# A change to a kernel

A Trainium2 kernel in Tile for eight cores. Each change is traced through the code before it is run; then its result is given, and at the end why.

## The inputs

From the reference program:

~~~python
kernel_name = 'mk_macaron_d1_jaxref_r8_d07b52'
~~~

The reference program's inputs, by name, type and shape, before any split over the cores:

~~~text
L0_attn_x: bfloat16 [4, 1024, 128]
L0_attn_w_qkv: bfloat16 [128, 384]
L0_attn_w_proj: bfloat16 [128, 128]
L0_ffn_router_w: bfloat16 [128, 14]
L0_ffn_rms_w: bfloat16 [14, 128]
L0_ffn_w1: bfloat16 [14, 128, 256]
L0_ffn_w2: bfloat16 [14, 256, 128]
L0_ffn_rms_w_s: bfloat16 [2, 128]
L0_ffn_w1_s: bfloat16 [2, 128, 256]
L0_ffn_w2_s: bfloat16 [2, 256, 128]
~~~

## The kernel

This version passes the check below. Parts that the changes do not touch are left out, as marked.

~~~python
import math
import ml_dtypes
import numpy as np
import concourse.bass as bass
from concourse import mybir
from concourse.libnrt import PhysicalAddress, get_dma_mask_from_physical, logical_to_physical_core_id
F32 = mybir.dt.float32
BF16 = mybir.dt.bfloat16
U32 = mybir.dt.uint32
ACT = mybir.ActivationFunctionType
ALU = mybir.AluOpType
AX = mybir.AxisListType
EPS = 1e-5
RMS_EPS = 1.1920929e-07
GATE_EPS = 1e-9
NODE = 128
CHIP = 8
H, DH = 16, 8
FAR = -1024.0
EXP_RANGE = 82.0
SHIFT = -3.0
SCALE = DH ** -0.5
def input_shard_spec():
    return {"L0_attn_x": (("core_a", "core_b"), None, None)}
def _bf(a):
    return np.asarray(a, np.float32).astype(ml_dtypes.bfloat16)
def _split3(v):
    v = np.asarray(v, np.float64)
    hi = _bf(v).astype(np.float64)
    mid = _bf(v - hi).astype(np.float64)
    lo = _bf(v - hi - mid).astype(np.float64)
    return hi, mid, lo
def _tables():
    plain = np.array([2.0 ** (-0.5 * (i + 1)) for i in range(H)])
    hi, mid, lo = _split3(plain / SCALE)
# ... lines 36 to 42 left out
    for par in range(2):
# ... lines 44 to 63 left out
    for g in range(4):
        for r in range(4):
            h = 4 * g + r
            for j in range(2):
                sc[32 * r + 8 + 3 * j, g] = hi[h]
                sc[32 * r + 9 + 3 * j, g] = mid[h]
                sc[32 * r + 10 + 3 * j, g] = lo[h]
            sc[32 * r + 14, 4 + g] = -hi[h]
            sc[32 * r + 15, 4 + g] = SHIFT / SCALE
    kc = kc.reshape(2, 128, 1024)
    qc = qc[:, :, None, :] + sc[None, :, 0:4, None]
    lim = ((EXP_RANGE - 6.0 * plain) / (SCALE * 128 * 1.03)) ** 2
    gt = np.zeros((128, 130), np.float32)
    gt[:, 0:128] = np.kron(np.eye(16), np.ones((8, 8)))
    gt[:, 128] = np.repeat(lim ** 8, 8)
    gt[:, 129] = 1.0
    return kc, qc, mk, sc, tk, tq, gt, plain
def kernel(tc, ins, outs):
    nc = tc.nc
    x_in = ins["L0_attn_x"]
    out = outs[0]
    kc_np, qc_np, mk_np, sc_np, tk_np, tq_np, gt_np, slopes = _tables()
    kc_d = nc.inline_tensor(_bf(kc_np), name="kc_tab")
    qc_d = nc.inline_tensor(_bf(qc_np), name="qc_tab")
    mk_d = nc.inline_tensor(_bf(mk_np), name="mk_tab")
    idf_d = nc.inline_tensor(np.eye(128, dtype=np.float32), name="idf_tab")
    idb_d = nc.inline_tensor(_bf(np.eye(128)), name="idb_tab")
    sc_d = nc.inline_tensor(sc_np, name="sc_tab")
    tk_d = nc.inline_tensor(tk_np, name="tk_tab")
    tq_d = nc.inline_tensor(tq_np, name="tq_tab")
    gt_d = nc.inline_tensor(gt_np, name="gt_tab")
    misc_np = np.zeros((128, 24), np.float32)
    misc_np[:, 0:14] = np.arange(14)[None, :]
    misc_np[:, 16:20] = -0.5
    misc_d = nc.inline_tensor(misc_np, name="misc_tab")
    par = nc.sync.partition_id() % 2
    with (
        tc.sbuf_pool(name="const", bufs=1) as cp,
        tc.sbuf_pool(name="big", bufs=1) as bp,
        tc.sbuf_pool(name="work", bufs=2) as wp,
        tc.sbuf_pool(name="abuf", bufs=14) as ap_,
# ... lines 105 to 107 left out
    ):
        class Bank:
            def __init__(self, tag, offset, bufs):
                self.kw = dict(tag=tag, offset=offset, bufs=bufs)
            def tile(self, shape, dtype, name):
                return ps.tile(shape, dtype, name=name, **self.kw)
        pz = Bank("z", 0, 2)
        pS = Bank("S", 0, 3)
        pSa = [Bank("S%d" % i, 4096 * i, 1) for i in range(3)]
        pye = Bank("ye", 8192, 2)
        pacc = Bank("acc", 12288, 1)
        pm = Bank("m", 14336, 1)
        tl = cp.tile([128, 8], F32, name="tl")
        nc.vector.memset(tl[:], 0.0)
        nc.scalar.activation(tl[:], tl[:], ACT.Silu)
        warm = cp.tile([128, 512], BF16, name="warm")
        nc.vector.memset(warm[:], 0.0)
        vaug = bp.tile([128, 8, 16, 32], BF16, name="vaug")
        nc.gpsimd.memset(vaug[:], 1.0)
        obuf = bp.tile([128, 4, 4, 2, 128], BF16, name="obuf")
        nc.vector.memset(obuf[:], 0.0)
        xt = bp.tile([128, 4, 128], BF16, name="xt")
        xv = x_in[0].rearrange("(t p two) d -> two p t d", two=2, p=128)
        nc.sync.dma_start(xt[:], xv[bass.ds(par, 1)].squeeze(0))
        rms_b = cp.tile([16, 128], BF16, name="rms_b")
        nc.scalar.dma_start(rms_b[0:2, :], ins["L0_ffn_rms_w_s"][:])
        nc.scalar.dma_start(rms_b[2:16, :], ins["L0_ffn_rms_w"][:])
        idb = cp.tile([128, 128], BF16, name="idb")
        nc.scalar.dma_start(idb[:], idb_d[:])
        misc = cp.tile([128, 24], F32, name="misc")
        nc.sync.dma_start(misc[:], misc_d[:])
        w1 = bp.tile([128, 16, 256], BF16, name="w1")
        w2 = bp.tile([128, 16, 2, 128], BF16, name="w2")
        nc.scalar.dma_start(w1[:, 0:2], ins["L0_ffn_w1_s"][:].rearrange("e d f -> d e f"))
        nc.sync.dma_start(w1[:, 2:6], ins["L0_ffn_w1"][0:4].rearrange("e d f -> d e f"))
        idf = cp.tile([128, 128], F32, name="idf")
        nc.scalar.dma_start(idf[:], idf_d[:])
        rw_b = cp.tile([128, 14], BF16, name="rw_b")
        nc.scalar.dma_start(rw_b[:], ins["L0_ffn_router_w"][:])
        for a, b in ((4, 10), (10, 14)):
            nc.sync.dma_start(w1[:, 2 + a:2 + b], ins["L0_ffn_w1"][a:b].rearrange("e d f -> d e f"))
        nc.scalar.dma_start(w2[:, 0:2], ins["L0_ffn_w2_s"][:].rearrange("e (p c) d -> p e c d", c=2))
        for a, b in ((0, 4), (4, 10), (10, 14)):
            nc.sync.dma_start(w2[:, 2 + a:2 + b], ins["L0_ffn_w2"][a:b].rearrange("e (p c) d -> p e c d", c=2))
        wqkv = bp.tile([128, 3, 4, 4, 8], BF16, name="wqkv")
        nc.sync.dma_start(wqkv[:], ins["L0_attn_w_qkv"][:].rearrange("d (t g r k) -> d t g r k", t=3, g=4, r=4))
        qc = bp.tile([128, 4, 512], BF16, name="qc")
        nc.sync.dma_start(qc[:], qc_d[:][bass.ds(par, 1)].squeeze(0))
        kc = bp.tile([128, 2, 512], BF16, name="kc")
        nc.sync.dma_start(kc[:], kc_d[:].rearrange("two p (s n) -> two p s n", s=2)[bass.ds(par, 1)].squeeze(0))
        sc = cp.tile([128, 8], F32, name="sc")
        nc.sync.dma_start(sc[:], sc_d[:])
        gtab = cp.tile([128, 130], F32, name="gtab")
        nc.sync.dma_start(gtab[:], gt_d[:])
        mk = cp.tile([128, 64], BF16, name="mk")
        nc.sync.dma_start(mk[:], mk_d[:][bass.ds(par, 1)].squeeze(0))
        wpj = bp.tile([128, 128], BF16, name="wpj")
        nc.sync.dma_start(wpj[:], ins["L0_attn_w_proj"][:])
        def warmup(n):
            for _ in range(n):
                wz = pz.tile([128, 2, 512], F32, name="wz")
                nc.tensor.matmul(wz[:, 0], warm[:, 0:128], warm[:], start=True, stop=True)
        rmsT = cp.tile([128, 16], F32, name="rmsT")
        w1s = bp.tile([128, 16, 256], BF16, name="w1s")
        wqa = bp.tile([128, 2, 4, 4, 32], BF16, name="wqa")
        hown = bp.tile([128, 2, 256], BF16, name="hown")
        hpeer = bp.tile([128, 2, 256], BF16, name="hpeer")
        kaug = bp.tile([128, 4, 2, 512], BF16, name="kaug")
        qaug = bp.tile([128, 4, 512], BF16, name="qaug")
        x1 = bp.tile([128, 4, 128], F32, name="x1")
        x2 = bp.tile([128, 4, 128], F32, name="x2")
        def prep_w1(e, eng):
            eng.tensor_scalar(w1s[:, e], w1[:, e], rmsT[:, e:e + 1], None, ALU.mult)
        def ln_stats(src, n):
            mv = wp.tile([128, n, 2], F32, name="mv%d" % n)
            st = wp.tile([128, n, 6], F32, name="st%d" % n)
            for t in range(n):
                nc.vector.bn_stats(st[:, t], src[:, t])
            for t in range(n):
                nc.vector.bn_aggr(mv[:, t], st[:, t])
            return mv
        class Pre:
            pass
        def g_norm(p, src, n):
            mv = ln_stats(src, n)
            ab = wp.tile([128, 2, n], F32, name="ab%d" % n)
            nc.vector.tensor_scalar(ab[:, 1], mv[:, :, 1], 1.0 + RMS_EPS, RMS_EPS * EPS, ALU.mult, ALU.add)
            pw = wp.tile([128, 2, n], F32, name="pw%d" % n)
            nc.gpsimd.tensor_tensor(pw[:, 1], ab[:, 1], misc[:, 16:16 + n], ALU.pow)
            nc.vector.tensor_scalar(ab[:, 0], mv[:, :, 1], EPS, None, ALU.add)
            nc.gpsimd.tensor_tensor(pw[:, 0], ab[:, 0], misc[:, 16:16 + n], ALU.pow)
            yield
            xs = wp.tile([128, n, 128], F32, name="xs%d" % n)
            for t in range(n):
                nc.vector.tensor_scalar(xs[:, t], src[:, t], mv[:, t, 0:1], pw[:, 1, t:t + 1], ALU.subtract, ALU.mult)
            yield
            tp = pm.tile([128, n, 128], F32, name="tp%d" % n)
            for t in range(n):
                nc.tensor.transpose(tp[:, t], xs[:, t], idf[:])
                if n == 4:
                    warmup(1)
            if n == 4:
                warmup(2)
            h16 = wp.tile([128, 128 * n], BF16, name="h16_%d" % n)
            p.h16 = [h16[:, 256 * i:256 * i + 256] for i in range(n // 2)]
            tpf = tp[:].rearrange("p t n -> p (t n)")
            for i in range(n // 2):
                nc.vector.tensor_copy(p.h16[i], tpf[:, 256 * i:256 * i + 256])
            p.n = n
            p.hi = h16
            p.lo = wp.tile([128, 128 * n], BF16, name="lo%d" % n)
            nc.vector.tensor_tensor(p.lo[:], tpf, h16[:], ALU.subtract)
            p.ir = wp.tile([128, n], F32, name="ir%d" % n)
            nc.vector.tensor_tensor(p.ir[:], pw[:, 0], ab[:, 1], ALU.mult)
            nc.vector.tensor_tensor(p.ir[:], p.ir[:], pw[:, 1], ALU.mult)
        def g_gates(p):
            n = p.n
            W = lambda shape, dt, name: wp.tile(shape, dt, name="%s_%d" % (name, n))
            lp = pm.tile([128, n, 14], F32, name="lp%d" % n)
            for t in range(n):
                nc.tensor.matmul(lp[:, t], p.hi[:, 128 * t:128 * t + 128], rw_b[:], start=True, stop=False)
                nc.tensor.matmul(lp[:, t], p.lo[:, 128 * t:128 * t + 128], rw_b[:], start=False, stop=True)
            lg = W([128, n, 14], F32, "lg")
            nc.vector.tensor_tensor(lg[:], lp[:], p.ir[:].unsqueeze(2).to_broadcast([128, n, 14]), ALU.mult)
            m8 = W([128, n, 8], F32, "m8")
            i8 = W([128, n, 8], U32, "i8")
            for t in range(n):
                nc.vector.max(m8[:, t], lg[:, t])
            ee = W([128, n, 2, 14], F32, "ee")
            d = W([128, n, 14], F32, "d")
            nc.vector.tensor_tensor(d[:], lg[:], m8[:, :, 0:1].to_broadcast([128, n, 14]), ALU.subtract)
            for t in range(n):
                nc.vector.max_index(i8[:, t], m8[:, t], lg[:, t])
            yield
            th = W([128, n, 14], F32, "th")
            nc.scalar.activation(th[:], d[:], ACT.Tanh, scale=0.5)
            idx = W([128, n, 2], F32, "idx")
            nc.vector.tensor_copy(idx[:], i8[:, :, 0:2])
            io = misc[:, 0:14].unsqueeze(1).to_broadcast([128, n, 14])
            o1 = W([128, n, 14], F32, "o1")
            o2 = W([128, n, 14], F32, "o2")
            nc.vector.tensor_tensor(o1[:], io, idx[:, :, 0:1].to_broadcast([128, n, 14]), ALU.is_equal)
            nc.vector.tensor_tensor(o2[:], io, idx[:, :, 1:2].to_broadcast([128, n, 14]), ALU.is_equal)
            yield
            nc.vector.tensor_scalar(th[:], th[:], -1.0, 1.0, ALU.mult, ALU.add)
            nc.vector.tensor_tensor(o1[:], o1[:], o2[:], ALU.add)
            rc = W([128, n, 14], F32, "rc")
            nc.vector.reciprocal(rc[:], th[:])
            nc.vector.tensor_scalar(ee[:, :, 0], rc[:], 2.0, -1.0, ALU.mult, ALU.add)
            nc.vector.tensor_tensor(ee[:, :, 1], ee[:, :, 0], o1[:], ALU.mult)
            yield
            sm = W([128, n, 2], F32, "sm")
            nc.vector.tensor_reduce(sm[:], ee[:], AX.X, ALU.add)
            dn = W([128, n], F32, "dn")
            nc.vector.scalar_tensor_tensor(dn[:], sm[:, :, 0], GATE_EPS, sm[:, :, 1], ALU.mult, ALU.add)
            nc.vector.reciprocal(dn[:], dn[:])
            p.gt = W([128, n, 16], F32, "gt")
            nc.vector.memset(p.gt[:, :, 0:2], 0.5)
            nc.vector.scalar_tensor_tensor(p.gt[:, :, 2:16], ee[:, :, 1], 0.5, dn[:].unsqueeze(2).to_broadcast([128, n, 14]), ALU.mult, ALU.mult)
        def run(*gens):
            for g in gens:
                for _ in g:
                    pass
        def u_z(k, h16):
            z = pz.tile([128, 2, 2, 256], F32, name="z")
            for e in range(2):
                for c in range(2):
                    nc.tensor.matmul(z[:, e, c], w1s[:, 2 * k + e, c::2], h16, start=True, stop=True)
            a = ap_.tile([128, 2, 2, 256], BF16, name="a")
            nc.scalar.activation(a[:], z[:], ACT.Silu)
            return a
        def u_ye(k, a):
            ye = pye.tile([128, 2, 2, 128], F32, name="ye")
            for t in range(2):
                for e in range(2):
                    for c in range(2):
                        nc.tensor.matmul(
                            ye[:, t, e], a[:, e, c, 128 * t:128 * t + 128], w2[:, 2 * k + e, c],
                            start=(t == 0 and e == 0 and c == 0), stop=(c == 1), skip_group_check=True,
                        )
            return ye
        class Ffn:
            def __init__(self, s, y, xin, dst, pooled):
                self.s, self.y, self.xin, self.dst, self.pooled = s, y, xin, dst, pooled
                self.late = []
                self.first = s == 0
                self.c = xin if not pooled else None
                self.acc = None
            def prod(self, k, ye, gt):
                gv = gt[:, :, 2 * k:2 * k + 2].unsqueeze(3).to_broadcast([128, 2, 2, 128])
                if k in self.pooled:
                    pr = gp_.tile([128, 2, 2, 128], F32, name="prf")
                    nc.vector.tensor_tensor(pr[:], ye[:], gv, ALU.mult)
                    if self.acc is None:
                        self.acc = pr
                    else:
                        nc.gpsimd.tensor_tensor(self.acc[:], self.acc[:], pr[:], ALU.add)
                    if k == self.pooled[-1]:
                        self.c = wp.tile([128, 2, 128], F32, name="cpool")
                        nc.gpsimd.tensor_tensor(self.c[:], self.acc[:, :, 0], self.xin, ALU.add)
                        nc.gpsimd.tensor_tensor(self.c[:], self.c[:], self.acc[:, :, 1], ALU.add)
                else:
                    pr = gp_.tile([128, 2, 2, 128], BF16, name="prb")
                    nc.vector.tensor_tensor(pr[:], ye[:], gv, ALU.mult)
                    self.late.append((k, pr))
            def accum(self):
                for k, pr in self.late:
                    for e in range(2):
                        nc.tensor.matmul(self.y, idb[:], pr[:, :, e], start=self.first, stop=True, skip_group_check=True)
                        self.first = False
                self.late = []
            def fold(self):
                self.accum()
                nc.vector.tensor_tensor(self.dst, self.y, self.c if not self.pooled else self.c[:], ALU.add)
        def g_attn_h(s):
            mv = ln_stats(x1[:, 2 * s:2 * s + 2], 2)
            va = wp.tile([128, 2], F32, name="va")
            nc.vector.tensor_scalar(va[:], mv[:, :, 1], EPS, None, ALU.add)
            rs = wp.tile([128, 2], F32, name="rs")
            nc.gpsimd.tensor_tensor(rs[:], va[:], misc[:, 16:18], ALU.pow)
            yield
            hn = wp.tile([128, 2, 128], BF16, name="hn")
            for t in range(2):
                nc.vector.tensor_scalar(hn[:, t], x1[:, 2 * s + t], mv[:, t, 0:1], rs[:, t:t + 1], ALU.subtract, ALU.mult)
            yield
            tp = pm.tile([128, 256], BF16, name="tpb")
            for t in range(2):
                nc.tensor.transpose(tp[:, 128 * t:128 * t + 128], hn[:, t], idb[:])
            nc.vector.tensor_copy(hown[:, s], tp[:])
        def phys(logical):
            return logical_to_physical_core_id(logical, 0, trn_type="TRN2")
        def engines(src, dst, n, skip=0):
            free = get_dma_mask_from_physical(src, dst)
            got = [e for e in range(16) if free >> e & 1][skip:skip + n]
            assert len(got) == n, (src, dst, free)
            return sum(1 << e for e in got)
        def send_peer(cc, s):
            for arm in tc.SwitchCoreId([mybir.EngineType.Pool], n=NODE):
                me = arm.pa.phys
                base = arm.logical - arm.logical % CHIP
                peer = phys(base + ((arm.logical % CHIP) ^ 1))
                pa = PhysicalAddress.from_phys(peer)
                cc.remote_dma(
                    hpeer[:, s], hown[:, s], remote_sem=cc.sems[s], pid=pa.pnc, routing_id=pa.rid,
                    dma_engine_mask=engines(me, peer, 8),
                )
            cc.wait_inc(cc.sems[s], 8, acquire=[hpeer[:, s]])
        def send_root(cc, s, fin):
            for arm in tc.SwitchCoreId([mybir.EngineType.Pool], n=NODE):
                me = arm.pa.phys
                rank = arm.logical % CHIP
                root = phys(arm.logical - rank)
                pa = PhysicalAddress.from_phys(root)
                for t in range(2):
                    cc.remote_dma(
                        obuf[:, 2 * s + t, rank // 2, rank % 2], fin[:, t], remote_sem=cc.sems[2 + s], pid=pa.pnc, routing_id=pa.rid,
                        dma_engine_mask=engines(me, root, 4, 4 * t),
                    )
                if rank == 0:
                    cc.wait_inc(cc.sems[2 + s], 64, acquire=[obuf[:, 2 * s:2 * s + 2]])
        def ho(s):
            return hown[:, s].rearrange("p (a n) -> p a n", a=4)
        def hp(s):
            return hpeer[:, s].rearrange("p (a n) -> p a n", a=4)
        def do_q(s, g):
            qp = pm.tile([128, 256], F32, name="qp")
            nc.tensor.matmul(qp[:], wqa[:, 0, g].rearrange("d r k -> d (r k)"), hown[:, s], start=True, stop=True)
            nc.vector.tensor_tensor(qaug[:, g, 256 * s:256 * s + 256], qp[:], qc[:, g, 256 * s:256 * s + 256], ALU.add)
        def put_k(kp, s, g, last):
            wk = wqa[:, 1, g].rearrange("d r k -> d (r k)")
            nc.tensor.matmul(kp[:, :, 0], wk, ho(s), start=True, stop=last, skip_group_check=True)
            nc.tensor.matmul(kp[:, :, 1], wk, hp(s), start=False, stop=last, skip_group_check=True)
        def do_k(s, g):
            kp = pm.tile([128, 4, 2, 64], F32, name="kp")
            put_k(kp[:], s, g, True)
            nc.vector.scalar_tensor_tensor(
                kaug[:, g, s], kp[:].rearrange("p a b n -> p (a b n)"), sc[:, 4 + g:5 + g], kc[:, s], ALU.add, ALU.add)
        def do_v(s):
            wv = wqkv[:, 2].rearrange("d g r k -> d (g r k)")
            vp = pm.tile([128, 4, 16, 8], F32, name="vp")
            for i, hx in enumerate((ho(s), hp(s))):
                for b in range(4):
                    nc.tensor.matmul(vp[64 * i:64 * i + 64, b].rearrange("p h k -> p (h k)"), hx[:, b], wv, start=True, stop=True, tile_position=(0, 64 * i))
            nc.vector.tensor_copy(vaug[:, 4 * s:4 * s + 4, :, 0:8].rearrange("p b h k -> p (b h) k"), vp[:].rearrange("p b h k -> p (b h) k"))
        def s_units(s, gs):
            b = 4 * s
            units = []
            for g in gs:
                if s:
                    units.append((512, [(g, 0, 0, 256, 0), (g, 1, 0, 256, 256)], False))
                    units.append((512, [(g, 2, 0, 256, 0), (g, 3, 0, 256, 256)], False))
                units.append((512, [
                    (g, b, 0, 64, 192), (g, b + 1, 64, 64, 128), (g, b + 2, 128, 64, 64), (g, b + 3, 192, 64, 0),
                    (g, b, 64, 192, 256), (g, b + 2, 192, 64, 448)], True))
            units.append((256, [(gs[0], b + 1, 128, 128, 0), (gs[1], b + 1, 128, 128, 128)], False))
            return units
        def pv_pieces(pieces, masked):
            if not masked:
                return pieces
            g, kb, q0, w, o = pieces[0]
            return [(g, kb, 0, 256, o)] + pieces[1:4] + pieces[5:]
        def attention(done):
# ... lines 410 to 418 left out
            def pv(item):
                s, gs, n, tot, (wid, pieces, masked), P = item
                if (s, gs[0]) not in accs:
                    pair = pacc.tile([128, 2, 256], F32, name="acc")
# ... lines 423 to 432 left out
                if n == tot - 1:
                    for g in gs:
                        ab = wp.tile([128, 256], BF16, name="accs%d" % g)
                        nc.vector.tensor_copy(ab[:], accs[(s, g)])
                        done[(s, g)] = ab
            for i, (s, gs, n, tot, u) in enumerate(units):
                wid, pieces, masked = u
                S = []
                for j in range(2):
                    S.append(pSa[j if i < 3 else (2 * i + j + 2) % 3].tile([128, 2, 512], F32, name="S"))
# ... lines 443 to 452 left out
                P = [pp_.tile([128, 2, 512], BF16, name="P") for _ in range(2)]
# ... lines 454 to 464 left out
        def g_out(s, done):
            tp = pm.tile([128, 2, 16, 32], BF16, name="otp")
            for t in range(2):
                for g in range(4):
                    nc.tensor.transpose(tp[:, t, 4 * g:4 * g + 4].rearrange("p r k -> p (r k)"), done[(s, g)][:, 128 * t:128 * t + 128], idb[:])
            rec = wp.tile([128, 2, 16, 1], F32, name="rec")
            nc.vector.reciprocal(rec[:], tp[:, :, :, 8:9])
            o_ = wp.tile([128, 2, 16, 8], BF16, name="o_")
            nc.vector.tensor_tensor(o_[:], tp[:, :, :, 0:8], rec[:].to_broadcast([128, 2, 16, 8]), ALU.mult)
            os_ = [o_[:, 0], o_[:, 1]]
            yield
            tq = pm.tile([128, 2, 128], BF16, name="tq")
            for t in range(2):
                nc.tensor.transpose(tq[:, t], os_[t].rearrange("p h k -> p (h k)"), idb[:])
            oT = wp.tile([128, 2, 128], BF16, name="oT")
            nc.vector.tensor_copy(oT[:], tq[:])
            yield
            pp = pm.tile([128, 2, 128], F32, name="pp")
            for t in range(2):
                nc.tensor.matmul(pp[:, t], oT[:, t], wpj[:], start=True, stop=True)
            nc.vector.tensor_tensor(x2[:, 2 * s:2 * s + 2], pp[:], x1[:, 2 * s:2 * s + 2], ALU.add)
            yield
        flag = cp.tile([1, 1], mybir.dt.int32, name="flag")
        def g_guard():
# ... lines 489 to 492 left out
            pg = pm.tile([128, 3, 128], F32, name="pg")
            for j, w in enumerate((wq, wk, wv)):
                nc.tensor.matmul(pg[:, j], w, w, start=True, stop=True)
            gb = wp.tile([128, 3, 128], BF16, name="gb")
            nc.vector.tensor_tensor(gb[:], pg[:], blk.unsqueeze(1).to_broadcast([128, 3, 128]), ALU.mult)
            yield
            top = wp.tile([128, 1], F32, name="top")
            nc.vector.tensor_reduce(top[:], gb[:].rearrange("p a b -> p (a b)"), AX.X, ALU.max, apply_absolute_value=True)
            cur = None
            for lvl in range(3):
                pa = pm.tile([128, 2, 128], F32, name="pa")
# ... lines 504 to 509 left out
                cur = wp.tile([128, 2, 128], BF16 if lvl < 2 else F32, name="gp%d" % lvl)
                nc.scalar.copy(cur[:], pa[:])
                yield
            pr = wp.tile([128, 128], F32, name="gpr")
            nc.vector.tensor_tensor(pr[:], cur[:, 0], cur[:, 1], ALU.mult)
            rs_ = wp.tile([128, 1], F32, name="grs")
            nc.vector.tensor_reduce(rs_[:], pr[:], AX.X, ALU.add)
            yield
            ph = pm.tile([128, 1], F32, name="ph")
            nc.tensor.matmul(ph[:], blk, rs_[:], start=True, stop=True)
            b1 = wp.tile([128, 1], F32, name="gb1")
            nc.vector.tensor_scalar(b1[:], ph[:], gtab[:, 128:129], None, ALU.is_gt)
            bad = wp.tile([128, 1], F32, name="gbad")
            nc.vector.scalar_tensor_tensor(bad[:], top[:], 16.0, b1[:], ALU.is_ge, ALU.add)
            yield
            pf = pm.tile([1, 1], F32, name="pf")
            nc.tensor.matmul(pf[:], bad[:], gtab[:, 129:130], start=True, stop=True)
            nc.vector.tensor_copy(flag[:], pf[:])
        def slow_attention():
            tkb = bp.tile([128, 1024], F32, name="tkb")
            nc.sync.dma_start(tkb[:], tk_d[:][bass.ds(par, 1)].squeeze(0).partition_broadcast(128))
            tqb = bp.tile([128, 4], F32, name="tqb")
            nc.sync.dma_start(tqb[:], tq_d[:][bass.ds(par, 1)].squeeze(0))
            far = bp.tile([128, 4, 1024], BF16, name="far")
# ... lines 534 to 537 left out
            osl = bp.tile([128, 4, 16, 8], BF16, name="osl")
            for g in range(4):
                qf = bp.tile([128, 512], F32, name="qf")
                kf = bp.tile([128, 2, 512], F32, name="kf")
                for s in range(2):
                    qp = pm.tile([128, 256], F32, name="qp")
                    nc.tensor.matmul(qp[:], wqa[:, 0, g].rearrange("d r k -> d (r k)"), hown[:, s], start=True, stop=True)
                    nc.vector.tensor_copy(qf[:, 256 * s:256 * s + 256], qp[:])
                    kp = pm.tile([128, 4, 2, 64], F32, name="kp")
                    put_k(kp[:], s, g, True)
                    nc.vector.tensor_copy(kf[:, s], kp[:].rearrange("p a b n -> p (a b n)"))
                for r in range(4):
                    h = 4 * g + r
                    for t in range(4):
                        nk = 256 * (t + 1)
                        S = pS.tile([128, 2, 512], F32, name="S")
# ... lines 554 to 558 left out
                        fb = wp.tile([128, 1024], F32, name="fb")
# ... lines 560 to 562 left out
                        nm = wp.tile([128, 1], F32, name="nm")
                        nc.vector.tensor_reduce(nm[:], fb[:, 0:nk], AX.X, ALU.max, negate=True)
                        pf_ = wp.tile([128, 1024], BF16, name="pfb")
                        nc.scalar.activation(pf_[:, 0:nk], fb[:, 0:nk], ACT.Exp, bias=nm[:])
                        acc = pacc.tile([128, 32], F32, name="acc")
                        for kb in range(2 * t + 2):
                            pt = pm.tile([128, 128], BF16, name="pt")
                            nc.tensor.transpose(pt[:], pf_[:, 128 * kb:128 * kb + 128], idb[:])
                            pts = wp.tile([128, 128], BF16, name="pts")
                            nc.vector.tensor_copy(pts[:], pt[:])
                            nc.tensor.matmul(acc[:], pts[:], vaug[:, kb, h], start=(kb == 0), stop=(kb == 2 * t + 1))
                        rc_ = wp.tile([128, 1], F32, name="rcs")
                        nc.vector.reciprocal(rc_[:], acc[:, 8:9])
                        nc.vector.tensor_scalar(osl[:, t, h], acc[:, 0:8], rc_[:], None, ALU.mult)
            for t in range(4):
                tq_ = pm.tile([128, 128], BF16, name="tq")
                nc.tensor.transpose(tq_[:], osl[:, t].rearrange("p h k -> p (h k)"), idb[:])
                oT = wp.tile([128, 128], BF16, name="oTs")
                nc.vector.tensor_copy(oT[:], tq_[:])
                pp = pm.tile([128, 128], F32, name="pp")
                nc.tensor.matmul(pp[:], oT[:], wpj[:], start=True, stop=True)
                nc.vector.tensor_tensor(x2[:, t], pp[:], x1[:, t], ALU.add)
        def chain(*gens):
            for g in gens:
                yield from g
        ov = out[:].rearrange("b (t p q) d -> p t b (q d)", t=4, q=2)
        ENG = {mybir.EngineType.Activation, mybir.EngineType.PE, mybir.EngineType.DVE, mybir.EngineType.Pool}
        with tc.collective(
            replica_groups=[list(range(8))], shared_outs=[hpeer[:], obuf[:]], sems=4,
        ) as cc:
            p = Pre()
            seq = [(s, k) for s in range(2) for k in range(8)]
            with tc.manual_schedule(engines=ENG):
                warmup(8)
                rmp = pm.tile([128, 16], BF16, name="rmp")
                nc.tensor.transpose(rmp[:], rms_b[:], idb[0:16, 0:16])
                warmup(5)
                nc.vector.tensor_copy(rmsT[:], rmp[:])
                for e in range(4):
                    nc.scalar.activation(w1s[:, e], w1[:, e], ACT.Copy, scale=rmsT[:, e:e + 1])
                nn = g_norm(p, xt, 4)
                next(nn)
                warmup(6)
                prep_w1(4, nc.vector)
                prep_w1(5, nc.vector)
                run(nn)
                a = []
                def z_next():
                    s, k = seq[len(a)]
                    a.append(u_z(k, p.h16[s]))
                z_next()
                gg = g_gates(p)
                next(gg)
                z_next()
                prep_w1(6, nc.vector)
                prep_w1(7, nc.vector)
                for e in range(8, 16):
                    prep_w1(e, nc.gpsimd)
                nc.gpsimd.memset(wqa[:], 0.0)
                for t in range(2):
                    nc.gpsimd.tensor_copy(wqa[:, t, :, :, 0:8], wqkv[:, t])
                z_next()
                run(gg)
                for _ in range(4):
                    z_next()
                ye = {}
                yt = pacc.tile([128, 2, 2, 128], F32, name="y")
                F = [Ffn(s, yt[:, s], xt[:, 2 * s:2 * s + 2], x1[:, 2 * s:2 * s + 2], (1, 2, 3)) for s in range(2)]
                def do_ye(n):
                    ye[n] = u_ye(seq[n][1], a[n])
                LATE = (6, 7)
                upto = (8, 9, 9, 10, 10, 11, 11, 12, 13, 14, 15, 16)
                def step(n):
                    if n + 1 < 8 + LATE[0] and n + 1 not in ye:
                        do_ye(n + 1)
                    s, k = seq[n]
                    F[s].accum()
                    F[s].prod(k, ye[n], p.gt[:, 2 * s:2 * s + 2])
                    while len(a) < (upto[n] if n < 12 else 16):
                        z_next()
                        if len(a) == 16:
                            nc.scalar.activation(tl[:], a[15][:, 0, 0, 0:8], ACT.Exp)
                    if 2 <= n <= 7 or n in (11, 12):
                        next(guard, None)
                do_ye(0)
                guard = g_guard()
# ... lines 649 to 651 left out
                hA = g_attn_h(0)
                next(hA)
                step(9)
                next(hA)
                step(10)
                run(hA)
            send_peer(cc, 0)
            with tc.manual_schedule(engines=ENG):
                step(11)
                do_q(0, 0)
                step(12)
                run(guard)
                do_q(0, 1)
                step(13)
                do_k(0, 0)
                F[1].fold()
            fin = [wp.tile([128, 2, 128], BF16, name="fin") for _ in range(2)]
            def ffn2(P2, a2, f):
                ys = []
                def f_z():
                    s, k = seq[len(a2)]
                    a2.append(u_z(k, P2[s].h16[0]))
                yt2 = pacc.tile([128, 2, 2, 128], F32, name="y")
                F2 = [Ffn(s, yt2[:, s], x2[:, 2 * s:2 * s + 2], fin[s][:], (1, 2, 3)) for s in range(2)]
                def f_ye(n):
                    ys.append((n, u_ye(seq[n][1], a2[n])))
                def f_prod():
                    n, ye_ = ys.pop(0)
                    s, k = seq[n]
                    F2[s].accum()
                    F2[s].prod(k, ye_, P2[s].gt)
                    if k == 7:
                        F2[s].fold()
                for n in range(16):
                    next(f, None)
                    if n + 2 == 8:
                        for _ in range(3):
                            next(f, None)
                    while len(a2) < min(16, n + 3):
                        f_z()
                    f_ye(n)
                    if len(ys) > 1:
                        f_prod()
                f_prod()
            def late_ffn():
                y = pacc.tile([128, 2, 128], F32, name="yl")
                G = Ffn(0, y[:], x1[:, 2:4], x1[:, 2:4], ())
                for k in LATE:
                    ye_ = u_ye(k, a[8 + k])
                    G.accum()
                    G.prod(k, ye_, p.gt[:, 2:4])
                    yield
                G.fold()
            def fast():
                p0, p1 = Pre(), Pre()
                done = {}
                a2 = []
                att = attention(done)
                with tc.manual_schedule(engines=ENG):
                    L = late_ffn()
                    for i in att:
                        if i == 0:
                            do_k(0, 1)
                            do_q(0, 2)
                            next(L)
                        elif i == 2:
                            do_k(0, 2)
                            next(L)
                        elif i == 3:
                            do_v(0)
                        elif i == 4:
                            do_q(0, 3)
                            run(L)
                        elif i == 5:
                            hB = g_attn_h(1)
                            next(hB)
                        elif i == 6:
                            do_k(0, 3)
                            next(hB)
                        elif i == 7:
                            run(hB)
                            break
                send_peer(cc, 1)
                with tc.manual_schedule(engines=ENG):
                    f = None
                    for i in att:
                        if i in QH:
                            do_q(1, QH.index(i))
                        elif i == VH:
                            do_v(1)
                        elif i in KH:
                            do_k(1, KH.index(i))
                        if i == 18:
                            f = chain(g_out(0, done), g_norm(p0, x2[:, 0:2], 2), g_gates(p0))
                        elif i < 0:
                            if not a2:
                                nc.scalar.activation(tl[:], tl[:], ACT.Silu)
                            run(f)
                            s, k = seq[len(a2)]
                            a2.append(u_z(k, p0.h16[0]))
                        if f:
                            next(f, None)
                    f = chain(g_out(1, done), g_norm(p1, x2[:, 2:4], 2), g_gates(p1))
                    ffn2((p0, p1), a2, f)
            def slow():
                L = late_ffn()
                run(L)
                run(g_attn_h(1))
                send_peer(cc, 1)
                slow_attention()
                p0, p1 = Pre(), Pre()
                run(g_norm(p0, x2[:, 0:2], 2), g_gates(p0))
                run(g_norm(p1, x2[:, 2:4], 2), g_gates(p1))
                ffn2((p0, p1), [], iter(()))
            QH = (8, 10, 22, 24)
            VH = 14
            KH = (12, 16, 26, 28)
            unsafe = nc.values_load(flag[0:1, 0:1], min_val=0, max_val=256)
            with tc.If(unsafe == 0, preferred_fallthrough_block=True) as arms:
                fast()
            with arms.Else():
                slow()
            for s in range(2):
                send_root(cc, s, fin[s])
                for t in range(2 * s, 2 * s + 2):
                    nc.sync.dma_start(ov[:, t], obuf[:, t].rearrange("p b q d -> p b (q d)"))
~~~

## The check

Each version is built for the chip and then run in the instruction-level simulator with its race detector on. The run must end, and the outputs must be finite and agree with the reference within bounds. A version can fail by a data race, a semaphore race, a deadlock, NaN or inf, wrong values, a read of memory that it has not written, or a refusal by the build. The simulator fills memory that was never written with NaN and refuses most reads of bytes that still belong to an earlier tile. Tile gives a tile its slot at its first write; tiles of one tag take their slots in the order in which the code first writes them, while other ready work may be reordered; a deadlock over slots is found when the kernel is built.

## Change 1, to the kernel above

~~~diff
--- before.py
+++ after.py
@@ -94,9 +94,8 @@
     gt_d = nc.inline_tensor(gt_np, name="gt_tab")
     misc_np = np.zeros((128, 24), np.float32)
     misc_np[:, 0:14] = np.arange(14)[None, :]
-    misc_np[:, 16:20] = -0.5
     misc_d = nc.inline_tensor(misc_np, name="misc_tab")
-    par = nc.sync.partition_id() % 2
+    parv = nc.vector.partition_id() % 2
     with (
         tc.sbuf_pool(name="const", bufs=1) as cp,
         tc.sbuf_pool(name="big", bufs=1) as bp,
@@ -117,38 +116,41 @@
         pye = Bank("ye", 8192, 2)
         pacc = Bank("acc", 12288, 1)
         pm = Bank("m", 14336, 1)
+        xall = bp.tile([128, 4, 2, 128], BF16, name="xall")
+        nc.sync.dma_start(xall[:], x_in[0].rearrange("(t p two) d -> p t two d", two=2, p=128))
+        rms_b = cp.tile([16, 128], BF16, name="rms_b")
+        nc.scalar.dma_start(rms_b[0:2, :], ins["L0_ffn_rms_w_s"][:])
+        w1 = bp.tile([128, 16, 256], BF16, name="w1")
+        w2 = bp.tile([128, 16, 2, 128], BF16, name="w2")
+        nc.sync.dma_start(w1[:, 0:2], ins["L0_ffn_w1_s"][:].rearrange("e d f -> d e f"))
+        nc.scalar.dma_start(rms_b[2:16, :], ins["L0_ffn_rms_w"][:])
+        idb = cp.tile([128, 128], BF16, name="idb")
+        nc.scalar.dma_start(idb[:], idb_d[:])
+        nc.sync.dma_start(w1[:, 2:6], ins["L0_ffn_w1"][0:4].rearrange("e d f -> d e f"))
+        idf = cp.tile([128, 128], F32, name="idf")
+        nc.scalar.dma_start(idf[:], idf_d[:])
+        rw_b = cp.tile([128, 14], BF16, name="rw_b")
+        nc.scalar.dma_start(rw_b[:], ins["L0_ffn_router_w"][:])
+        misc = cp.tile([128, 24], F32, name="misc")
+        nc.scalar.dma_start(misc[:], misc_d[:])
         tl = cp.tile([128, 8], F32, name="tl")
         nc.vector.memset(tl[:], 0.0)
         nc.scalar.activation(tl[:], tl[:], ACT.Silu)
         warm = cp.tile([128, 512], BF16, name="warm")
         nc.vector.memset(warm[:], 0.0)
+        half = cp.tile([128, 2], F32, name="half")
+        nc.gpsimd.memset(half[:], -0.5)
         vaug = bp.tile([128, 8, 16, 32], BF16, name="vaug")
         nc.gpsimd.memset(vaug[:], 1.0)
         obuf = bp.tile([128, 4, 4, 2, 128], BF16, name="obuf")
         nc.vector.memset(obuf[:], 0.0)
         xt = bp.tile([128, 4, 128], BF16, name="xt")
-        xv = x_in[0].rearrange("(t p two) d -> two p t d", two=2, p=128)
-        nc.sync.dma_start(xt[:], xv[bass.ds(par, 1)].squeeze(0))
-        rms_b = cp.tile([16, 128], BF16, name="rms_b")
-        nc.scalar.dma_start(rms_b[0:2, :], ins["L0_ffn_rms_w_s"][:])
-        nc.scalar.dma_start(rms_b[2:16, :], ins["L0_ffn_rms_w"][:])
-        idb = cp.tile([128, 128], BF16, name="idb")
-        nc.scalar.dma_start(idb[:], idb_d[:])
-        misc = cp.tile([128, 24], F32, name="misc")
-        nc.sync.dma_start(misc[:], misc_d[:])
-        w1 = bp.tile([128, 16, 256], BF16, name="w1")
-        w2 = bp.tile([128, 16, 2, 128], BF16, name="w2")
-        nc.scalar.dma_start(w1[:, 0:2], ins["L0_ffn_w1_s"][:].rearrange("e d f -> d e f"))
-        nc.sync.dma_start(w1[:, 2:6], ins["L0_ffn_w1"][0:4].rearrange("e d f -> d e f"))
-        idf = cp.tile([128, 128], F32, name="idf")
-        nc.scalar.dma_start(idf[:], idf_d[:])
-        rw_b = cp.tile([128, 14], BF16, name="rw_b")
-        nc.scalar.dma_start(rw_b[:], ins["L0_ffn_router_w"][:])
         for a, b in ((4, 10), (10, 14)):
             nc.sync.dma_start(w1[:, 2 + a:2 + b], ins["L0_ffn_w1"][a:b].rearrange("e d f -> d e f"))
         nc.scalar.dma_start(w2[:, 0:2], ins["L0_ffn_w2_s"][:].rearrange("e (p c) d -> p e c d", c=2))
         for a, b in ((0, 4), (4, 10), (10, 14)):
             nc.sync.dma_start(w2[:, 2 + a:2 + b], ins["L0_ffn_w2"][a:b].rearrange("e (p c) d -> p e c d", c=2))
+        par = nc.sync.partition_id() % 2
         wqkv = bp.tile([128, 3, 4, 4, 8], BF16, name="wqkv")
         nc.sync.dma_start(wqkv[:], ins["L0_attn_w_qkv"][:].rearrange("d (t g r k) -> d t g r k", t=3, g=4, r=4))
         qc = bp.tile([128, 4, 512], BF16, name="qc")
@@ -193,9 +195,9 @@
             ab = wp.tile([128, 2, n], F32, name="ab%d" % n)
             nc.vector.tensor_scalar(ab[:, 1], mv[:, :, 1], 1.0 + RMS_EPS, RMS_EPS * EPS, ALU.mult, ALU.add)
             pw = wp.tile([128, 2, n], F32, name="pw%d" % n)
-            nc.gpsimd.tensor_tensor(pw[:, 1], ab[:, 1], misc[:, 16:16 + n], ALU.pow)
+            nc.gpsimd.tensor_tensor(pw[:, 1], ab[:, 1], half[:, 0:n], ALU.pow)
             nc.vector.tensor_scalar(ab[:, 0], mv[:, :, 1], EPS, None, ALU.add)
-            nc.gpsimd.tensor_tensor(pw[:, 0], ab[:, 0], misc[:, 16:16 + n], ALU.pow)
+            nc.gpsimd.tensor_tensor(pw[:, 0], ab[:, 0], half[:, 0:n], ALU.pow)
             yield
             xs = wp.tile([128, n, 128], F32, name="xs%d" % n)
             for t in range(n):
@@ -204,19 +206,15 @@
             tp = pm.tile([128, n, 128], F32, name="tp%d" % n)
             for t in range(n):
                 nc.tensor.transpose(tp[:, t], xs[:, t], idf[:])
-                if n == 4:
-                    warmup(1)
-            if n == 4:
-                warmup(2)
-            h16 = wp.tile([128, 128 * n], BF16, name="h16_%d" % n)
-            p.h16 = [h16[:, 256 * i:256 * i + 256] for i in range(n // 2)]
+            h16 = wp.tile([128, 128 * n], BF16, name="h16")
+            p.h16 = h16[:]
             tpf = tp[:].rearrange("p t n -> p (t n)")
-            for i in range(n // 2):
-                nc.vector.tensor_copy(p.h16[i], tpf[:, 256 * i:256 * i + 256])
+            nc.vector.tensor_copy(h16[:], tpf)
+            p.lo = wp.tile([128, 128 * n], BF16, name="lo%d" % n)
+            nc.vector.tensor_tensor(p.lo[:], tpf, h16[:], ALU.subtract)
+            yield
             p.n = n
             p.hi = h16
-            p.lo = wp.tile([128, 128 * n], BF16, name="lo%d" % n)
-            nc.vector.tensor_tensor(p.lo[:], tpf, h16[:], ALU.subtract)
             p.ir = wp.tile([128, n], F32, name="ir%d" % n)
             nc.vector.tensor_tensor(p.ir[:], pw[:, 0], ab[:, 1], ALU.mult)
             nc.vector.tensor_tensor(p.ir[:], p.ir[:], pw[:, 1], ALU.mult)
@@ -324,7 +322,7 @@
             va = wp.tile([128, 2], F32, name="va")
             nc.vector.tensor_scalar(va[:], mv[:, :, 1], EPS, None, ALU.add)
             rs = wp.tile([128, 2], F32, name="rs")
-            nc.gpsimd.tensor_tensor(rs[:], va[:], misc[:, 16:18], ALU.pow)
+            nc.gpsimd.tensor_tensor(rs[:], va[:], half[:], ALU.pow)
             yield
             hn = wp.tile([128, 2, 128], BF16, name="hn")
             for t in range(2):
@@ -352,19 +350,20 @@
                     dma_engine_mask=engines(me, peer, 8),
                 )
             cc.wait_inc(cc.sems[s], 8, acquire=[hpeer[:, s]])
-        def send_root(cc, s, fin):
+        def send_root(cc, sem, ts, fin):
             for arm in tc.SwitchCoreId([mybir.EngineType.Pool], n=NODE):
                 me = arm.pa.phys
                 rank = arm.logical % CHIP
                 root = phys(arm.logical - rank)
                 pa = PhysicalAddress.from_phys(root)
-                for t in range(2):
+                ne = 8 // len(ts)
+                for i, t in enumerate(ts):
                     cc.remote_dma(
-                        obuf[:, 2 * s + t, rank // 2, rank % 2], fin[:, t], remote_sem=cc.sems[2 + s], pid=pa.pnc, routing_id=pa.rid,
-                        dma_engine_mask=engines(me, root, 4, 4 * t),
+                        obuf[:, t, rank // 2, rank % 2], fin[:, t % 2], remote_sem=sem, pid=pa.pnc, routing_id=pa.rid,
+                        dma_engine_mask=engines(me, root, ne, ne * i),
                     )
                 if rank == 0:
-                    cc.wait_inc(cc.sems[2 + s], 64, acquire=[obuf[:, 2 * s:2 * s + 2]])
+                    cc.wait_inc(sem, 64, acquire=[obuf[:, ts[0]:ts[-1] + 1]])
         def ho(s):
             return hown[:, s].rearrange("p (a n) -> p a n", a=4)
         def hp(s):
@@ -588,11 +587,12 @@
         ov = out[:].rearrange("b (t p q) d -> p t b (q d)", t=4, q=2)
         ENG = {mybir.EngineType.Activation, mybir.EngineType.PE, mybir.EngineType.DVE, mybir.EngineType.Pool}
         with tc.collective(
-            replica_groups=[list(range(8))], shared_outs=[hpeer[:], obuf[:]], sems=4,
+            replica_groups=[list(range(8))], shared_outs=[hpeer[:], obuf[:]], sems=5,
         ) as cc:
-            p = Pre()
+            P1 = Pre(), Pre()
             seq = [(s, k) for s in range(2) for k in range(8)]
             with tc.manual_schedule(engines=ENG):
+                nc.vector.tensor_copy(xt[:], xall[:, :, bass.ds(parv, 1)].squeeze(2))
                 warmup(8)
                 rmp = pm.tile([128, 16], BF16, name="rmp")
                 nc.tensor.transpose(rmp[:], rms_b[:], idb[0:16, 0:16])
@@ -600,20 +600,26 @@
                 nc.vector.tensor_copy(rmsT[:], rmp[:])
                 for e in range(4):
                     nc.scalar.activation(w1s[:, e], w1[:, e], ACT.Copy, scale=rmsT[:, e:e + 1])
-                nn = g_norm(p, xt, 4)
-                next(nn)
-                warmup(6)
-                prep_w1(4, nc.vector)
-                prep_w1(5, nc.vector)
-                run(nn)
                 a = []
                 def z_next():
                     s, k = seq[len(a)]
-                    a.append(u_z(k, p.h16[s]))
+                    a.append(u_z(k, P1[s].h16))
+                nA, nB = (g_norm(P1[s], xt[:, 2 * s:2 * s + 2], 2) for s in range(2))
+                gA, gB = (g_gates(P1[s]) for s in range(2))
+                next(nA)
+                warmup(3)
+                next(nA)
+                next(nB)
+                next(nA)
                 z_next()
-                gg = g_gates(p)
-                next(gg)
+                run(nA)
+                next(gA)
+                next(nB)
+                prep_w1(4, nc.vector)
+                prep_w1(5, nc.vector)
                 z_next()
+                next(gA)
+                next(nB)
                 prep_w1(6, nc.vector)
                 prep_w1(7, nc.vector)
                 for e in range(8, 16):
@@ -622,9 +628,17 @@
                 for t in range(2):
                     nc.gpsimd.tensor_copy(wqa[:, t, :, :, 0:8], wqkv[:, t])
                 z_next()
-                run(gg)
-                for _ in range(4):
-                    z_next()
+                next(gA)
+                run(nB)
+                z_next()
+                run(gA)
+                next(gB)
+                z_next()
+                next(gB)
+                z_next()
+                next(gB)
+                z_next()
+                run(gB)
                 ye = {}
                 yt = pacc.tile([128, 2, 2, 128], F32, name="y")
                 F = [Ffn(s, yt[:, s], xt[:, 2 * s:2 * s + 2], x1[:, 2 * s:2 * s + 2], (1, 2, 3)) for s in range(2)]
@@ -637,7 +651,7 @@
                         do_ye(n + 1)
                     s, k = seq[n]
                     F[s].accum()
-                    F[s].prod(k, ye[n], p.gt[:, 2 * s:2 * s + 2])
+                    F[s].prod(k, ye[n], P1[s].gt)
                     while len(a) < (upto[n] if n < 12 else 16):
                         z_next()
                         if len(a) == 16:
@@ -670,7 +684,7 @@
                 ys = []
                 def f_z():
                     s, k = seq[len(a2)]
-                    a2.append(u_z(k, P2[s].h16[0]))
+                    a2.append(u_z(k, P2[s].h16))
                 yt2 = pacc.tile([128, 2, 2, 128], F32, name="y")
                 F2 = [Ffn(s, yt2[:, s], x2[:, 2 * s:2 * s + 2], fin[s][:], (1, 2, 3)) for s in range(2)]
                 def f_ye(n):
@@ -682,24 +696,37 @@
                     F2[s].prod(k, ye_, P2[s].gt)
                     if k == 7:
                         F2[s].fold()
-                for n in range(16):
+                for n in range(15):
                     next(f, None)
-                    if n + 2 == 8:
-                        for _ in range(3):
-                            next(f, None)
                     while len(a2) < min(16, n + 3):
                         f_z()
                     f_ye(n)
                     if len(ys) > 1:
                         f_prod()
                 f_prod()
+                yl = []
+                for i in range(2):
+                    y = pye.tile([128, 2, 128], F32, name="yel")
+                    for e in range(2):
+                        for c in range(2):
+                            nc.tensor.matmul(
+                                y[:, e], a2[15][:, e, c, 128 * i:128 * i + 128], w2[:, 14 + e, c],
+                                start=(e == 0 and c == 0), stop=(c == 1), skip_group_check=True)
+                    yl.append(y)
+                F2[1].accum()
+                cf = wp.tile([128, 2, 128], F32, name="cf")
+                nc.vector.tensor_tensor(cf[:], yt2[:, 1], F2[1].c[:], ALU.add)
+                for i in range(2):
+                    for e in range(2):
+                        nc.vector.scalar_tensor_tensor(
+                            fin[1][:, i] if e else cf[:, i], yl[i][:, e], P2[1].gt[:, i, 14 + e:15 + e], cf[:, i], ALU.mult, ALU.add)
             def late_ffn():
                 y = pacc.tile([128, 2, 128], F32, name="yl")
                 G = Ffn(0, y[:], x1[:, 2:4], x1[:, 2:4], ())
                 for k in LATE:
                     ye_ = u_ye(k, a[8 + k])
                     G.accum()
-                    G.prod(k, ye_, p.gt[:, 2:4])
+                    G.prod(k, ye_, P1[1].gt)
                     yield
                 G.fold()
             def fast():
@@ -748,7 +775,7 @@
                                 nc.scalar.activation(tl[:], tl[:], ACT.Silu)
                             run(f)
                             s, k = seq[len(a2)]
-                            a2.append(u_z(k, p0.h16[0]))
+                            a2.append(u_z(k, p0.h16))
                         if f:
                             next(f, None)
                     f = chain(g_out(1, done), g_norm(p1, x2[:, 2:4], 2), g_gates(p1))
@@ -771,7 +798,7 @@
                 fast()
             with arms.Else():
                 slow()
-            for s in range(2):
-                send_root(cc, s, fin[s])
-                for t in range(2 * s, 2 * s + 2):
-                    nc.sync.dma_start(ov[:, t], obuf[:, t].rearrange("p b q d -> p b (q d)"))
+            for i, ts in enumerate(((0, 1), (2,), (3,))):
+                send_root(cc, cc.sems[2 + i], ts, fin[ts[0] // 2])
+                for t in ts:
+                    (nc.scalar if t == 3 else nc.sync).dma_start(ov[:, t], obuf[:, t].rearrange("p b q d -> p b (q d)"))
~~~

### Trace

1. The diff in order.
- `misc_np[:, 16:20] = -0.5` goes; `parv = nc.vector.partition_id() % 2` is new; `par` moves below the w2 loads.
- `xall` [128,4,2,128] BF16 is loaded by sync; weight DMAs are reordered; `half` [128,2] F32 is set on GpSimd; the dynamic `xt` DMA goes.
- `g_norm`: pow exponent from `half`; warmups removed; one tag `h16`; a third yield.
- `g_attn_h`: exponent from `half[:]`.
- `send_root`: takes `sem, ts, fin`; engine count `8 // len(ts)`; sems 4 to 5.
- Main block: `xt` copied from `xall` on VectorE; two n=2 norms and gates interleaved; z calls respread; gates from `P1[s].gt`.
- `ffn2`: 15 loop trips, three extra `next(f)` removed, new tail with `yel` (tag ye), `cf`, `fin[1]`.
- `late_ffn`, `fast`: renamed operands. Final loop: three sends, t=3 stored through scalar.

2. Does `xt` hold the same rows? Old: "(t p two) d -> two p t d" indexed at par. New: "p t two d", then `xall[:, :, bass.ds(parv, 1)].squeeze(2)`, shape [128,4,128] from [128,4,1,128]. Row 256t+2p+par in both. The copy comes first inside the manual block, before any reader of `xt` (`g_norm`, Ffn's `xin`). Partitions stay in dim 0, and parv is an offset of 0 or 128 elements along the row, element-aligned as the Trainium skill's SBUF page asks. The register is VectorE's own, the engine that issues the copy. Closed.

3. Who still reads `misc[:, 16:20]`? The printed users, two in `g_norm` and one in `g_attn_h`, all moved to `half`. `misc[:, 0:14]` remains, with its DMA on scalar. `half[:, 0:n]` needs n ≤ 2: every printed call of `g_norm` now passes 2. `half` is written by `nc.gpsimd.memset` before its GpSimd readers, each Q7 core on its own partitions. The left-out guard and attention lines are not visible; the diff touches none of them. `par` is defined before its first remaining use, the `qc` load. Closed.

4. Interleaving by hand. nA: first next stats and pow; second xs; then nB stats; third nA: two transposes to `tp`, `h16`, `lo`, yield. z0 uses `P1[0].h16`, set there. `run(nA)` sets n, hi, ir, so `next(gA)`, which reads `p.n`, `p.hi`, `p.ir`, finds them. nB second next: xs; prep of 4, 5; z1 uses w1s 2, 3 from ScalarE. `next(gA)`; nB third; prep of 6, 7; z2 uses 4, 5. gA third; `run(nB)`; z3 uses 6, 7; `run(gA)` makes gt; gB's three nexts alternate with z4, z5, z6; `run(gB)`. Seven z calls, as 1+1+1+4 before; step(0) brings the eighth through upto[0]=8.

5. Can bank m (one slot) deadlock in that order? The sequence is rmp, tpA, lpA, tpB, lpB. Each tile has its last reader before the generator yields: `lo` for tp, `lg` for lp. On VectorE the reader of tpA (`h16`, `lo`) precedes anything waiting on lpA. On PE, z2 waits for prep 4, 5 on VectorE, and those wait on nothing later on PE. ScalarE's Tanh for A sits after Silu z1, and its input `d` is earlier on VectorE. No cycle.

6. Two-slot tags now carrying four tiles. `h16`: P1[0], P1[1], p0, p1. P1[0]'s last reader is z7 and P1[1]'s is z15 of the first FFN, both before p0's first write. `gt_2`: p0 follows step(7); in `fast` p1 takes p0's slot, whose last reader is prod 7, run at n=8, a trip before p1's first write at n=9. `ab2`/`pw2` of A are read in `run(nA)` while B holds the other slot; the third user comes much later. Closed.

7. Does removing the three extra nexts starve s=1 in `ffn2`? Chain f: g_out yields 3, g_norm 3, g_gates 3. Next 4: stats; 5: xs; 6: `p.h16` set; 7: hi, ir, lp; 8, 9: gate stages; 10: gt, then exhausted. Next m happens at n = m-1. z8 is asked for at n=6 (`len(a2) < 9`), and the entries that a2 already had use p0. h16 is there from n=5. `P2[1].gt` is first read by prod 8, run at n=9, after that trip's tenth next. It arrives with nothing to spare, but in program order. In `slow` both norms and gates are complete beforehand. Closed.

8. Tail of `ffn2`. At n=13 a2 reaches 16. At n=14, `f_ye(14)`, prod 13; after the loop prod 14 (k=6) goes to `late`. `yel` tiles are 1 KiB in banks at 8192 and 10240, freed by prods 13 and 14, which VectorE does not hold behind yel. Matmuls use `a2[15]` and `w2[:, 14 + e, c]`; seq[15] = (1,7), 2k = 14. Flags: e=0,c=0 start clears the bank's bits and overwrites; e=0,c=1 adds; e=1,c=0 finds clear bits and overwrites; e=1,c=1 adds. That matches the Trainium skill's PSUM rule for `first_mm`.

9. Is any term lost? `F2[1].accum()` adds k=6; k=0, 4, 5 were added by later prods; k=1,2,3 and x2 are in `F2[1].c`, made at k=3. `cf = yt2[:, 1] + c`; e=0 updates `cf[:, i]`, e=1 writes `fin[1][:, i]`, with gates 14 and 15. Eight units are covered. Each VectorE instruction has one PSUM tensor input; the pointer scalar is F32 [128,1]. The in-place cf has exact overlap. The cf read-after-write on VectorE is not safe by queue order alone, but the tiles are tracked and Tile emits the wait, the listed order being kept. `fin[0]` is folded at n=8, before fin[1]'s first write.

10. Sends. ts=(0,1): ne=4, skips 0 and 4; ts=(2,) and (3,): ne=8, skip 0. Eight free engines to the root were already required (4 + skip 4). Per sem: 8 cores × 8 engine increments = 64, equal to `wait_inc(sem, 64`. Indices: sems 2, 3, 4 of 5; fin 0, 1, 1; `t % 2` gives 0, 1, 0, 1; acquires cover obuf 0:2, 2:3, 3:4. Only rank 0 waits, and it sends its own share before each wait, so no mutual wait arises. Different groups use different semaphores, so increments cannot be mixed. The t=3 store on scalar is a plain HWDGE DMA, reading what the third acquire names.

11. Space: added xall 2 KiB, cf 2 × 1 KiB; removed xs4 alone 2 × 2 KiB, plus h16_4, lo4 and the n=4 gate tiles. Net use falls.

12. Weighing. No fault was met. The riskiest new access is `P2[1].gt` at n=9, closed by the tenth `next(f, None)` of that same trip; next is the register-offset VectorE read of `xall`, closed by step 2, though the builder's handling of it is unseen. The forecast is a pass.

Verdict before the run: it passes the check (chance of passing: 83 in 100).

### Result

The version passed the check.

## Why change 1 passed

A near version deadlocked:

~~~text
concourse.bass_interp.DeadlockException: Deadlock detected!
Tile qp_1591 (needed by I-1592, InstMatmult from kernel.py::373) is waiting for a slot of tag 'm' of pool 'ps' (bufs=1); all of that tag's slots are held by tp2_1564.
If the tiles on a line above must be live at the same time, raise bufs= for their tag or give some of them another tag.
If tiles on the same bytes must be live at the same time, give one of them other bytes, for example with offset= or a larger ring window.
Core 0, ins I-1593, InstTensorTensor from kernel.py::374 deadlocked waiting for instruction I-1592, InstMatmult from kernel.py::373 to complete in instruction I-1593
[cut]
~~~

From that version to this one:

~~~diff
--- before.py
+++ after.py
@@ -211,9 +211,9 @@
             tpf = tp[:].rearrange("p t n -> p (t n)")
             nc.vector.tensor_copy(h16[:], tpf)
+            p.lo = wp.tile([128, 128 * n], BF16, name="lo%d" % n)
+            nc.vector.tensor_tensor(p.lo[:], tpf, h16[:], ALU.subtract)
             yield
             p.n = n
             p.hi = h16
-            p.lo = wp.tile([128, 128 * n], BF16, name="lo%d" % n)
-            nc.vector.tensor_tensor(p.lo[:], tpf, h16[:], ALU.subtract)
             p.ir = wp.tile([128, n], F32, name="ir%d" % n)
             nc.vector.tensor_tensor(p.ir[:], pw[:, 0], ab[:, 1], ALU.mult)
~~~

`g_norm` now yields right after its `tp` tile, and bank `m` has one slot (`pm = Bank("m", 14336, 1)`). The easiest place to break it is the second attention loop in `fast`. The trips listed in `QH`, `VH` and `KH` first run `do_q`, `do_v` or `do_k`, which take a `pm` tile, and only then, once `f` is set at `i == 18`, call `next(f, None)`.

Here the generator's last read of `tp`, `nc.vector.tensor_tensor(p.lo[:], tpf, h16[:], ALU.subtract)`, stands before the yield. By the time another caller asks for `m`, every reader of `tp` is already ahead in program order.

In the near version the subtraction stood after the yield. The message has `qp_1591` waiting for tag `m` (bufs=1), held by `tp2_1564`, and the `do_q` add I-1593 stuck behind matmul I-1592. Under `manual_schedule` that add precedes the subtraction on VectorE, yet its matmul needs the slot that the subtraction frees.

The pair is named. The site is likely `do_q(1, 3)` at `i == 24`: started at 18, `f` makes its sixth call, the one that opens `tp`, at 23. This assumes one yield per value of `i` in the left-out part of `attention`.

The slot rule comes from the message, the order from the code. The build found the cycle, so nothing reached a chip.

The trace in hindsight. The forecast was right. Step 5 holds the deciding fact, "Each tile has its last reader before the generator yields: `lo` for tp". It applied it only to "rmp, tpA, lpA, tpB, lpB", where the near version would also have got through: no other `m` tile is opened between the third call of either norm and its `run`. The attention loop, where `do_q` competes for the slot, was not walked, and step 12 ranked `P2[1].gt` as riskiest instead.

Step 10 is false in "Only rank 0 waits": `wait_inc` only declares a count; the later `dma_start` of `obuf` carries the wait, padded at the join for other ranks.

The pass settles, for the simulator, the register-offset read of `xall` left open in step 12. Steps 3 and 7 touch left-out code.

To carry over. When a change adds a yield inside a generator that takes a tile from a one-slot PSUM tag, check that the tile's last reader stands before that yield, and check every loop that interleaves the generator with other users of the tag.
